# A change to a kernel

A Trainium2 kernel in Tile. Each change is traced through the code before it is run; then its result is given, and at the end why.

## The inputs

The reference program's inputs, by name, type and shape:

~~~text
x: float32 [16, 256, 256]
ctx_1024: float32 [16, 77, 256]
L0_attn_w_qkv: float32 [768, 256]
L0_attn_w_out: float32 [256, 256]
L0_attn_b_out: float32 [256]
L0_xattn_Wq: float32 [256, 256]
L0_xattn_bq: float32 [256]
L0_xattn_Wk: float32 [256, 256]
L0_xattn_bk: float32 [256]
L0_xattn_Wv: float32 [256, 256]
L0_xattn_bv: float32 [256]
L0_ffn_ln1_weight: float32 [256]
L0_ffn_ln1_bias: float32 [256]
L0_ffn_ln2_weight: float32 [256]
L0_ffn_ln2_bias: float32 [256]
L0_ffn_qkv_weight: float32 [384, 256]
L0_ffn_proj_weight: float32 [256, 256]
L0_ffn_router_weight: float32 [8, 256]
L0_ffn_moe_w1: float32 [8, 256, 512]
L0_ffn_moe_w2: float32 [8, 512, 256]
~~~

## The kernel

This version passes the check below.

~~~python
from contextlib import ExitStack
import concourse.bass as bass
import concourse.tile as tile
from concourse import mybir
from concourse.ap import dram_disjoint_views
from concourse.masks import make_identity
from concourse._compat import with_exitstack
FP = mybir.dt.float32
AF = mybir.ActivationFunctionType
ALU = mybir.AluOpType
AX = mybir.AxisListType
PSUM = bass.MemoryType.PSUM
P = 128
S = 16
N = 256
D = 256
NT = N // P
NC = D // P
H = 16
HD = D // H
G = 4
R = H // G
CTX = 77
NE = 8
FF = 512
NF = FF // P
HH = 8
KVW = P + HH
EPS = 1e-5
TURNS = (12, 4)
STEP = 2
DT = STEP * NT
BULK = 400
START_LAG = 2
END_LAG = 3
WE = NC * FF + NF * D
FP_I = mybir.dt.int32
def picks(n, d):
    def until(d):
        pairs = 2 * N * STEP * (d + 1)
        if d == n // STEP - 1:
            return (pairs + NE * (P - 1)) // P
        return max(0, -(-(pairs - NE * (P - 1)) // P))
    return until(d) - (until(d - 1) if d else 0)
@with_exitstack
def decoder_kernel(
    ctx: ExitStack,
    tc: tile.TileContext,
    x: bass.AP,
    ctxT: bass.AP,
    w_qkvT: bass.AP,
    w_outT: bass.AP,
    wqT: bass.AP,
    wkT: bass.AP,
    wvT: bass.AP,
    w_qkv3T: bass.AP,
    w_projT: bass.AP,
    w_routerT: bass.AP,
    cols: bass.AP,
    rows: bass.AP,
    w1: bass.AP,
    w2: bass.AP,
    out: bass.AP,
):
    nc = tc.nc
    const = ctx.enter_context(tc.tile_pool(name="const", bufs=1))
    io = ctx.enter_context(tc.tile_pool(name="io", bufs=2))
    one = ctx.enter_context(tc.tile_pool(name="one", bufs=1))
    two = ctx.enter_context(tc.tile_pool(name="two", bufs=2))
    small = ctx.enter_context(tc.tile_pool(name="small", bufs=3))
    hpool = ctx.enter_context(tc.tile_pool(name="hpool", bufs=2))
    ps_a = ctx.enter_context(tc.tile_pool(name="ps_a", bufs=2, space=PSUM))
    ps_k = ctx.enter_context(tc.tile_pool(name="ps_k", bufs=1, space=PSUM))
    ps_b = ctx.enter_context(tc.tile_pool(name="ps_b", bufs=1, space=PSUM))
    ps_e = ctx.enter_context(tc.tile_pool(name="ps_e", bufs=4, space=PSUM))
    def chunked(src, width, name):
        t = const.tile([P, src.shape[0] // P, width], FP, name=name)
        nc.sync.dma_start(out=t, in_=src.rearrange("(c p) o -> p c o", p=P))
        return t
    def load_x(b):
        t = io.tile([P, NT, D], FP, tag="xb", name=f"xb_{b}")
        nc.sync.dma_start(out=t, in_=x[b].rearrange("(t p) d -> p t d", p=P))
        return t
    def load_context(b0):
        t = two.tile([P, NC, 2 * CTX], FP, tag="ct", name=f"ct_{b0}")
        nc.sync.dma_start(
            out=t, in_=ctxT[:, b0 * CTX : (b0 + 2) * CTX].rearrange("(c p) n -> p c n", p=P)
        )
        return t
    x_next = [load_x(0)]
    wqkv_sb = chunked(w_qkvT, 3 * D, "wqkv_sb")
    rows_sb = const.tile([P, 2, D], FP, name="rows_sb")
    nc.sync.dma_start(out=rows_sb, in_=rows.partition_broadcast(P))
    wout_sb = chunked(w_outT, D, "wout_sb")
    cols_sb = const.tile([P, 6, NC], FP, name="cols_sb")
    nc.sync.dma_start(out=cols_sb, in_=cols)
    ct_next = [load_context(0)]
    wk_sb = chunked(wkT, D, "wk_sb")
    wv_sb = chunked(wvT, D, "wv_sb")
    wq_sb = chunked(wqT, D, "wq_sb")
    x_next.append(load_x(1))
    wqkv3_sb = chunked(w_qkv3T, D + 2 * G * HD, "wqkv3_sb")
    wproj_sb = chunked(w_projT, D, "wproj_sb")
    wr_sb = chunked(w_routerT, NE, "wr_sb")
    we_sb = const.tile([P, NE * WE], FP, name="we_sb")
    for e in range(NE):
        lo = e * WE
        nc.sync.dma_start(
            out=we_sb[:, lo : lo + NC * FF].rearrange("p (c f) -> p c f", c=NC),
            in_=w1[e].rearrange("(c p) f -> p c f", p=P),
        )
        nc.sync.dma_start(
            out=we_sb[:, lo + NC * FF : lo + WE].rearrange("p (c d) -> p c d", c=NF),
            in_=w2[e].rearrange("(c p) d -> p c d", p=P),
        )
    b_out, bv = rows_sb[:, 0, :], rows_sb[:, 1, :]
    bq, bk, ln1_w, ln1_b, ln2_w, ln2_b = (cols_sb[:, i, :] for i in range(6))
    ident = const.tile([P, P], FP, name="ident")
    make_identity(nc, ident)
    neg_half = const.tile([P, 4], FP, name="neg_half")
    nc.gpsimd.memset(neg_half, -0.5)
    bd = const.tile([P, KVW], FP, name="bd")
    nc.gpsimd.memset(bd, 1.0)
    for lo, width, pat in ((0, P, [[-HD, HH], [0, HD]]), (P, HH, [[-HD, HH]])):
        v = bd[:, lo : lo + width]
        if len(pat) == 2:
            v = v.rearrange("p (h m) -> p h m", m=HD)
        nc.gpsimd.affine_select(
            out=v, in_=v, pattern=pat, compare_op=ALU.is_ge, fill=0.0, base=0, channel_multiplier=1
        )
        nc.gpsimd.affine_select(
            out=v,
            in_=v,
            pattern=[[-s, n] for s, n in pat],
            compare_op=ALU.is_ge,
            fill=0.0,
            base=HD - 1,
            channel_multiplier=-1,
        )
    before = const.tile([P, NE, NE], FP, name="before")
    nc.gpsimd.memset(before, 1.0)
    nc.gpsimd.affine_select(
        out=before,
        in_=before,
        pattern=[[1, NE], [-1, NE]],
        compare_op=ALU.is_gt,
        fill=0.0,
        base=0,
        channel_multiplier=0,
    )
    earlier = const.tile([P, P], FP, name="earlier")
    ones = const.tile([P, P], FP, name="ones")
    nc.gpsimd.memset(ones, 1.0)
    nc.gpsimd.affine_select(
        out=earlier, in_=ones, pattern=[[1, P]], compare_op=ALU.is_gt, fill=0.0, base=0, channel_multiplier=-1
    )
    n_picks = max(picks(n, d) for n in TURNS for d in range(n // STEP))
    count_i = const.tile([P, max(n_picks, NE)], FP_I, name="count_i")
    nc.gpsimd.iota(count_i, pattern=[[1, max(n_picks, NE)]], base=0, channel_multiplier=0)
    count = const.tile([P, max(n_picks, NE)], FP, name="count")
    nc.vector.tensor_copy(count, count_i)
    region, slots_in, slots_out, scatters, first_slot, pad_slot = [], [], [], [], [], []
    for u, n in enumerate(TURNS):
        blocks = n * N // P + 1
        region.append(blocks)
        shape = [(NE * blocks + 2) * P, D]
        slots_in.append(tc.dram_tile(shape, FP, name=f"slots_in_{u}"))
        slots_out.append(tc.dram_tile(shape, FP, name=f"slots_out_{u}"))
        scatters.append(dram_disjoint_views(slots_in[u], 2 * NT * n + NE))
        for lst, rise in ((first_slot, 0), (pad_slot, 1)):
            ti = const.tile([P, NE], FP_I, name=f"slot_i_{u}_{rise}")
            nc.gpsimd.iota(ti, pattern=[[blocks * P, NE]], base=0, channel_multiplier=rise)
            tf = const.tile([P, NE], FP, name=f"slot_f_{u}_{rise}")
            nc.vector.tensor_copy(tf, ti)
            lst.append(tf)
    residual = tc.dram_tile([S, N, D], FP, name="residual")
    def clear_slots(x1):
        zeros = hpool.tile([P, FF], FP, tag="h", name="zeros")
        nc.vector.tensor_scalar(zeros, x1.rearrange("p t d -> p (t d)"), 0.0, None, ALU.mult)
        for u, blocks in enumerate(region):
            stand_in = slots_in[u][NE * blocks * P :, :].rearrange("(p r) d -> p (r d)", p=P)
            nc.scalar.dma_start(out=stand_in, in_=zeros)
            rows_of = slots_out[u].rearrange("(p r) d -> p (r d)", p=P)
            rows_of = rows_of.rearrange("p (k m) -> p k m", m=FF)
            k = rows_of.shape[1]
            nc.scalar.dma_start(out=rows_of, in_=zeros.unsqueeze(1).to_broadcast([P, k, FF]))
    at_all = const.tile([P, S * NT, 2], FP_I, name="at_all")
    ws_all = const.tile([P, S * NT, NE], FP, name="ws_all")
    v1 = const.tile([P, NT, NC, KVW], FP, name="v1")
    nc.gpsimd.memset(v1[:, :, :, P:], 1.0)
    k_all = const.tile([P, NT, G, S, HD], FP, name="k_all")
    v_all = const.tile([P, NT, G, HD, S], FP, name="v_all")
    def transposed(ps, src, name):
        pt = ps.tile([P, NC, N], FP, tag="pm", name=f"pt_{name}")
        for c in range(NC):
            for t in range(NT):
                nc.tensor.transpose(pt[:, c, bass.ts(t, P)], src[:, t, bass.ts(c, P)], ident)
        return pt
    def transposed_sb(ps, src, name):
        pt = transposed(ps, src, name)
        t = one.tile([P, NC, N], FP, tag="tTb" if ps is ps_b else "tTa", name=f"tT_{name}")
        nc.scalar.copy(t, pt)
        return t
    def project(dst, lhsT, rhs):
        for c in range(NC):
            nc.tensor.matmul(dst, lhsT=lhsT(c), rhs=rhs(c), start=(c == 0), stop=(c == NC - 1))
    def normalized(dst, src, nt, name):
        st = small.tile([P, 4, 6], FP, tag="bn_st", name=f"st_{name}")
        mv = small.tile([P, 4, 2], FP, tag="bn_mv", name=f"mv_{name}")
        for t in range(nt):
            nc.vector.bn_stats(st[:, t, :], src[:, t, :])
            nc.vector.bn_aggr(mv[:, t, :], st[:, t, :])
        rstd = small.tile([P, 4], FP, tag="rstd", name=f"rstd_{name}")
        nc.gpsimd.tensor_scalar(rstd[:, :nt], mv[:, :nt, 1], EPS, None, ALU.add)
        nc.gpsimd.tensor_tensor(rstd[:, :nt], rstd[:, :nt], neg_half[:, :nt], ALU.pow)
        shift = small.tile([P, 4], FP, tag="shift", name=f"shift_{name}")
        nc.vector.scalar_tensor_tensor(
            shift[:, :nt], mv[:, :nt, 0], -1.0, rstd[:, :nt], ALU.mult, ALU.mult
        )
        for t in range(nt):
            nc.scalar.activation(
                dst[:, t, :],
                src[:, t, :],
                AF.Identity,
                bias=shift[:, t : t + 1],
                scale=rstd[:, t : t + 1],
            )
    def elu_plus_one(dst, src, name):
        e = two.tile([P, N * NC], FP, tag="elu", name=f"elu_{name}")
        e = e[:, : src.free_size()]
        if len(src.shape) == 3:
            e = e.rearrange("p (a b) -> p a b", b=src.shape[2])
        nc.scalar.activation(e, src, AF.Relu, scale=-1.0)
        nc.scalar.activation(e, e, AF.Exp, scale=-1.0)
        nc.vector.scalar_tensor_tensor(dst, src, 0.0, e, ALU.max, ALU.add)
    def linear_attention(b, xb):
        xT = transposed_sb(ps_a, xb, f"x_{b}")
        pq = ps_a.tile([P, NC, N], FP, tag="pm", name=f"pq_{b}")
        for j in range(NC):
            project(pq[:, j, :], lambda c: wqkv_sb[:, c, bass.ts(j, P)], lambda c: xT[:, c, :])
        q = one.tile([P, NC, N], FP, tag="q1", name=f"q1_{b}")
        elu_plus_one(q, pq, f"q_{b}")
        k = one.tile([P, NT, D], FP, tag="k1", name=f"k1_{b}")
        v = v1
        for t in range(NT):
            pkv = ps_a.tile([P, 2 * D], FP, tag="pm", name=f"pkv_{b}_{t}")
            project(pkv, lambda c: xT[:, c, bass.ts(t, P)], lambda c: wqkv_sb[:, c, D:])
            elu_plus_one(k[:, t, :], pkv[:, :D], f"k_{b}_{t}")
            nc.scalar.copy(v[:, t, :, :P], pkv[:, D:].rearrange("p (j m) -> p j m", m=P))
        pkv = ps_a.tile([P, NC, KVW], FP, tag="pm", name=f"pks_{b}")
        for j in range(NC):
            for t in range(NT):
                nc.tensor.matmul(
                    pkv[:, j, :],
                    lhsT=k[:, t, bass.ts(j, P)],
                    rhs=v[:, t, j, :],
                    start=(t == 0),
                    stop=(t == NT - 1),
                )
        kv = one.tile([P, NC, KVW], FP, tag="kv", name=f"kv_{b}")
        nc.vector.tensor_tensor(kv, pkv, bd.unsqueeze(1).to_broadcast([P, NC, KVW]), ALU.mult)
        attn = one.tile([P, NT, D], FP, tag="attna", name=f"attn_{b}")
        for t in range(NT):
            pn = ps_a.tile([P, NC, KVW], FP, tag="pm", name=f"pn_{b}_{t}")
            for j in range(NC):
                nc.tensor.matmul(
                    pn[:, j, :], lhsT=q[:, j, bass.ts(t, P)], rhs=kv[:, j, :], start=True, stop=True
                )
            z = small.tile([P, NC, HH], FP, tag="z", name=f"z_{b}_{t}")
            nc.vector.tensor_scalar(z, pn[:, :, P:], 1e-6, None, ALU.add)
            nc.vector.reciprocal(z, z)
            nc.vector.tensor_tensor(
                attn[:, t, :].rearrange("p (j h m) -> p j h m", j=NC, m=HD),
                pn[:, :, :P].rearrange("p j (h m) -> p j h m", m=HD),
                z.unsqueeze(3).to_broadcast([P, NC, HH, HD]),
                ALU.mult,
            )
        yield
        aT = transposed_sb(ps_a, attn, f"a1_{b}")
        po = ps_a.tile([P, NT, D], FP, tag="pm", name=f"po1_{b}")
        for t in range(NT):
            project(po[:, t, :], lambda c: aT[:, c, bass.ts(t, P)], lambda c: wout_sb[:, c, :])
        y = one.tile([P, NT, D], FP, tag="x1", name=f"x1_{b}")
        nc.gpsimd.tensor_tensor(y, xb, b_out.unsqueeze(1).to_broadcast([P, NT, D]), ALU.add)
        nc.vector.tensor_tensor(y, po, y, ALU.add)
        normalized(y, y, NT, f"n1_{b}")
        return y
    def context_keys(b0, ct):
        pk = ps_a.tile([P, NC, 2 * CTX], FP, tag="pm", name=f"pk_{b0}")
        kT = two.tile([P, NC, 2 * CTX], FP, tag="kT", name=f"kT_{b0}")
        for j in range(NC):
            project(pk[:, j, :], lambda c: wk_sb[:, c, bass.ts(j, P)], lambda c: ct[:, c, :])
        for j in range(NC):
            nc.vector.tensor_scalar(kT[:, j, :], pk[:, j, :], bk[:, j : j + 1], None, ALU.add)
        return kT
    def cross_attention(b, x1, ct, kT):
        own = bass.ts(b % 2, CTX)
        pv = ps_a.tile([P, D], FP, tag="pm", name=f"pv_{b}")
        project(pv[:CTX, :], lambda c: ct[:, c, own], lambda c: wv_sb[:, c, :])
        v = one.tile([P, D], FP, tag="v2", name=f"v2_{b}")
        nc.vector.tensor_tensor(v[:CTX, :], pv[:CTX, :], bv[:CTX, :], ALU.add)
        xT = transposed_sb(ps_a, x1, f"x1_{b}")
        pq = ps_a.tile([P, NC, N], FP, tag="pm", name=f"pq2_{b}")
        for j in range(NC):
            project(pq[:, j, :], lambda c: wq_sb[:, c, bass.ts(j, P)], lambda c: xT[:, c, :])
        q = one.tile([P, NC, N], FP, tag="q2", name=f"q2_{b}")
        for j in range(NC):
            nc.scalar.activation(q[:, j, :], pq[:, j, :], AF.Identity, bias=bq[:, j : j + 1])
        psc = ps_a.tile([P, NT, CTX], FP, tag="pm", name=f"psc_{b}")
        for t in range(NT):
            project(psc[:, t, :], lambda c: q[:, c, bass.ts(t, P)], lambda c: kT[:, c, own])
        nmax = small.tile([P, NT], FP, tag="nmax", name=f"nmax_{b}")
        nc.vector.tensor_reduce(nmax, psc, AX.X, ALU.max, negate=True)
        p = one.tile([P, NT, CTX], FP, tag="p2", name=f"p2_{b}")
        total = small.tile([P, NT], FP, tag="total", name=f"total_{b}")
        for t in range(NT):
            nc.scalar.activation(
                p[:, t, :],
                psc[:, t, :],
                AF.Exp,
                bias=nmax[:, t : t + 1],
                accum_out=total[:, t : t + 1],
            )
        nc.vector.reciprocal(total, total)
        yield
        pt = ps_a.tile([P, NT, P], FP, tag="pm", name=f"ptp_{b}")
        for t in range(NT):
            nc.tensor.transpose(pt[:CTX, t, :], p[:, t, :], ident)
        pT = one.tile([P, NT, P], FP, tag="pT", name=f"pT_{b}")
        nc.scalar.copy(pT[:CTX], pt[:CTX])
        pa = ps_a.tile([P, NT, D], FP, tag="pm", name=f"pa_{b}")
        for t in range(NT):
            nc.tensor.matmul(pa[:, t, :], lhsT=pT[:CTX, t, :], rhs=v[:CTX, :], start=True, stop=True)
        y = two.tile([P, NT, D], FP, tag="x2", bufs=3, name=f"x2_{b}")
        for t in range(NT):
            nc.vector.scalar_tensor_tensor(
                y[:, t, :], pa[:, t, :], total[:, t : t + 1], x1[:, t, :], ALU.mult, ALU.add
            )
        normalized(y, y, NT, f"n2_{b}")
        return y
    def product(a, b, shape, name):
        n = shape[2] * shape[3]
        pr = two.tile([P, R * S * HD], FP, tag="prod", name=name)
        pr = pr[:, : R * n].rearrange("p (r i j) -> p r i j", r=R, j=shape[3])
        nc.vector.tensor_tensor(pr, a.to_broadcast(shape), b.to_broadcast(shape), ALU.mult)
        return pr
    def score_views(sc, n):
        sc = sc.rearrange("p t h s -> p (t h s)")[:, : NT * H * n]
        sc4 = sc.rearrange("p (t h n) -> p t h n", t=NT, n=n)
        return sc, sc4, sc.rearrange("p (a n) -> p a n", n=n)
    def scores(s, x2):
        n = s + 1
        y = one.tile([P, NT, D], FP, tag="yk", name=f"y3_{s}")
        normalized(y, x2, NT, f"n3_{s}")
        pt = transposed(ps_k, y, f"n3_{s}")
        xT = one.tile([P, NC, N], FP, tag="tTk", name=f"tT_n3_{s}")
        for c in range(NC):
            nc.scalar.activation(
                xT[:, c, :],
                pt[:, c, :],
                AF.Identity,
                bias=ln1_b[:, c : c + 1],
                scale=ln1_w[:, c : c + 1],
            )
        q = one.tile([P, NT, D], FP, tag="q3", name=f"q3_{s}")
        for t in range(NT):
            pq = ps_k.tile([P, D + 2 * G * HD], FP, tag="pm", name=f"pq3_{s}_{t}")
            project(pq, lambda c: xT[:, c, bass.ts(t, P)], lambda c: wqkv3_sb[:, c, :])
            nc.scalar.mul(q[:, t, :], pq[:, :D], 1.0 / HD**0.5)
            for kv, lo in ((k_all[:, t, :, s, :], D), (v_all[:, t, :, :, s], D + G * HD)):
                nc.scalar.copy(kv, pq[:, lo : lo + G * HD].rearrange("p (g d) -> p g d", d=HD))
        yield
        sc = two.tile([P, NT, H, S], FP, tag="sc", name=f"sc_{s}")
        _, sc4, _ = score_views(sc, n)
        for t in range(NT):
            with tc.high_priority(offset=-BULK):
                for g in range(G):
                    hs = slice(g * R, (g + 1) * R)
                    qh = q[:, t, g * R * HD : (g + 1) * R * HD].rearrange("p (r d) -> p r d", d=HD)
                    pr = product(
                        qh.unsqueeze(2),
                        k_all[:, t, g, :n, :].unsqueeze(1),
                        [P, R, n, HD],
                        f"qk_{s}_{t}_{g}",
                    )
                    nc.vector.tensor_reduce(sc4[:, t, hs, :], pr, AX.X, ALU.add)
            yield
        return sc
    def values(s, x2, sc):
        n = s + 1
        sc, sc4, sc3 = score_views(sc, n)
        mx = small.tile([P, NT * H], FP, tag="mx", name=f"mx_{s}")
        nc.vector.tensor_reduce(mx, sc3, AX.X, ALU.max)
        nc.vector.tensor_tensor(
            sc3, sc3, mx.unsqueeze(2).to_broadcast([P, NT * H, n]), ALU.subtract
        )
        nc.scalar.activation(sc, sc, AF.Exp)
        total = small.tile([P, NT * H], FP, tag="total3", name=f"total3_{s}")
        nc.vector.tensor_reduce(total, sc3, AX.X, ALU.add)
        nc.vector.reciprocal(total, total)
        yield
        attn = one.tile([P, NT, D], FP, tag="attnb", name=f"attn3_{s}")
        attn4 = attn.rearrange("p t (h d) -> p t h d", d=HD)
        with tc.high_priority(offset=-BULK):
            for t, g in ((t, g) for t in range(NT) for g in range(G)):
                hs = slice(g * R, (g + 1) * R)
                pr = product(
                    sc4[:, t, hs, :].unsqueeze(2),
                    v_all[:, t, g, :, :n].unsqueeze(1),
                    [P, R, HD, n],
                    f"pv_{s}_{t}_{g}",
                )
                nc.vector.tensor_reduce(attn4[:, t, hs, :], pr, AX.X, ALU.add)
        attn3 = attn.rearrange("p t (h d) -> p (t h) d", d=HD)
        nc.vector.tensor_tensor(
            attn3, attn3, total.unsqueeze(2).to_broadcast([P, NT * H, HD]), ALU.mult
        )
        yield
        aT = transposed_sb(ps_b, attn, f"a3_{s}")
        po = ps_b.tile([P, NT, D], FP, tag="pm", name=f"po3_{s}")
        for t in range(NT):
            project(po[:, t, :], lambda c: aT[:, c, bass.ts(t, P)], lambda c: wproj_sb[:, c, :])
        h = two.tile([P, NT, D], FP, tag="y4", bufs=STEP + 2, name=f"y4_{s}")
        nc.vector.tensor_tensor(h, po, x2, ALU.add)
        return h
    def router(xT, top, hot, name):
        gate = small.tile([P, NT, NE], FP, tag="gates", name=f"gates_{name}")
        pl = ps_b.tile([P, NT, NE], FP, tag="pm", name=f"pl_{name}")
        for t in range(NT):
            project(pl[:, t, :], lambda c: xT[:, c, bass.ts(t, P)], lambda c: wr_sb[:, c, :])
        nmax = small.tile([P, NT], FP, tag="nmax", name=f"nmaxg_{name}")
        nc.vector.tensor_reduce(nmax, pl, AX.X, ALU.max, negate=True)
        total = small.tile([P, NT], FP, tag="total", name=f"totalg_{name}")
        for t in range(NT):
            nc.scalar.activation(
                gate[:, t, :],
                pl[:, t, :],
                AF.Exp,
                bias=nmax[:, t : t + 1],
                accum_out=total[:, t : t + 1],
            )
        nc.vector.reciprocal(total, total)
        nc.vector.tensor_tensor(gate, gate, total.unsqueeze(2).to_broadcast([P, NT, NE]), ALU.mult)
        idx = small.tile([P, NT, NE], mybir.dt.uint32, tag="idx", name=f"idx_{name}")
        for t in range(NT):
            nc.vector.max(top[:, t, :], gate[:, t, :])
            nc.vector.max_index(idx[:, t, :], top[:, t, :], gate[:, t, :])
        idx_f = small.tile([P, NT, 2], FP, tag="idx_f", name=f"idx_f_{name}")
        nc.vector.tensor_copy(idx_f, idx[:, :, :2])
        for t in range(NT):
            shape = [P, 2, NE]
            nc.vector.tensor_tensor(
                hot[:, t, :, :],
                count[:, :NE].unsqueeze(1).to_broadcast(shape),
                idx_f[:, t, :].unsqueeze(2).to_broadcast(shape),
                ALU.is_equal,
            )
    def dispatch(u, d, b0, y4, hot, state):
        name = f"{u}_{d}"
        n, blocks = TURNS[u], region[u]
        ending = d == n // STEP - 1
        grid = [P, DT, NE]
        m = one.tile(grid, FP, tag="dm", name=f"dm_{name}")
        nc.vector.tensor_tensor(m, hot[:, :, 0, :], hot[:, :, 1, :], ALU.add)
        cm = two.tile([P, DT + 1, NE], FP, tag="dcm", name=f"dcm_{name}")
        if d:
            nc.vector.tensor_copy(cm[:, 0, :], state["cm"][:, DT, :])
        else:
            nc.vector.memset(cm[:, 0, :], 0.0)
        for t in range(DT):
            nc.vector.tensor_tensor(cm[:, t + 1, :], cm[:, t, :], m[:, t, :], ALU.add)
        pc = ps_b.tile([P, DT + 1, NE], FP, tag="pm", name=f"pc_{name}")
        nc.tensor.matmul(pc, lhsT=ones, rhs=cm, start=True, stop=False)
        nc.tensor.matmul(pc[:, :DT, :], lhsT=earlier, rhs=m, start=False, stop=True)
        slot = one.tile(grid, FP, tag="slot", name=f"slot_{name}")
        nc.vector.tensor_tensor(
            slot, pc[:, :DT, :], first_slot[u].unsqueeze(1).to_broadcast(grid), ALU.add
        )
        of = one.tile([P, DT, 2, NE], FP, tag="of", name=f"of_{name}")
        nc.vector.tensor_tensor(of, hot, slot.unsqueeze(2).to_broadcast([P, DT, 2, NE]), ALU.mult)
        at_f = small.tile([P, DT, 2], FP, tag="at_f", name=f"at_f_{name}")
        nc.vector.tensor_reduce(at_f, of, AX.X, ALU.add)
        at = at_all[:, b0 * NT : b0 * NT + DT, :]
        nc.vector.tensor_copy(at, at_f)
        total = small.tile([P, NE], FP, tag="cnt_f", name=f"cnt_f_{name}")
        nc.vector.tensor_copy(total, pc[:, DT, :])
        for t in range(DT):
            for i in range(2):
                nc.gpsimd.indirect_dma_start(
                    out=scatters[u][2 * (d * DT + t) + i],
                    out_offset=bass.IndirectOffsetOnAxis(ap=at[:, t, i : i + 1], axis=0),
                    in_=y4[t // NT][:, t % NT, :],
                    in_offset=None,
                )
        if ending:
            pad = small.tile([P, NE], FP_I, tag="pad", name=f"pad_{name}")
            nc.vector.tensor_tensor(pad, total, pad_slot[u], ALU.add)
            for e in range(NE):
                nc.gpsimd.indirect_dma_start(
                    out=scatters[u][2 * NT * n + e],
                    out_offset=bass.IndirectOffsetOnAxis(ap=pad[:, e : e + 1], axis=0),
                    in_=y4[e % STEP][:, e // STEP % NT, :],
                    in_offset=None,
                )
        k = picks(n, d)
        cnt = small.tile([P, NE], FP_I, tag="cnt", name=f"cnt_{name}")
        nc.vector.tensor_scalar(cnt, total, float(P - 1 if ending else 0), None, ALU.add)
        nc.vector.tensor_scalar(cnt, cnt, 7, None, ALU.logical_shift_right)
        free = small.tile([P, NE], FP, tag="free", name=f"free_{name}")
        if d:
            run = state["run"]
            nc.vector.tensor_tensor(free, cnt, run, ALU.subtract)
        else:
            run = small.tile([P, NE], FP, tag="run", name=f"run0_{name}")
            nc.vector.memset(run, 0.0)
            nc.vector.tensor_copy(free, cnt)
        sq = small.tile([P, NE, NE], FP, tag="sq", name=f"sq_{name}")
        nc.vector.tensor_tensor(sq, before, free.unsqueeze(1).to_broadcast([P, NE, NE]), ALU.mult)
        prior = small.tile([P, NE], FP, tag="prior", name=f"prior_{name}")
        nc.vector.tensor_reduce(prior, sq, AX.X, ALU.add)
        until = small.tile([P, NE], FP, tag="until", name=f"until_{name}")
        nc.vector.tensor_tensor(until, prior, free, ALU.add)
        shape = [P, k, NE]
        past = one.tile([P, n_picks, NE], FP, tag="past", name=f"past_{name}")[:, :k, :]
        nc.vector.tensor_tensor(
            past,
            count[:, :k].unsqueeze(2).to_broadcast(shape),
            until.unsqueeze(1).to_broadcast(shape),
            ALU.is_ge,
        )
        who = small.tile([P, n_picks], FP, tag="who", name=f"who_{name}")[:, :k]
        nc.vector.tensor_reduce(who, past, AX.X, ALU.add)
        nc.vector.tensor_tensor(
            past,
            count[:, :NE].unsqueeze(1).to_broadcast(shape),
            who.unsqueeze(2).to_broadcast(shape),
            ALU.is_equal,
        )
        shift = small.tile([P, NE], FP, tag="shift_b", name=f"shift_b_{name}")
        nc.vector.tensor_tensor(shift, run, prior, ALU.subtract)
        nc.vector.tensor_tensor(past, past, shift.unsqueeze(1).to_broadcast(shape), ALU.mult)
        row = small.tile([P, n_picks], FP, tag="row", name=f"row_{name}")[:, :k]
        nc.vector.tensor_reduce(row, past, AX.X, ALU.add)
        nc.vector.scalar_tensor_tensor(row, who, float(blocks), row, ALU.mult, ALU.add)
        nc.vector.tensor_tensor(row, row, count[:, :k], ALU.add)
        row_i = two.tile([P, n_picks], FP_I, tag="row_i", name=f"row_i_{name}")[:, :k]
        nc.vector.tensor_scalar(row_i, row, float(NE * blocks), float(P), ALU.min, ALU.mult)
        col = two.tile([P, n_picks], FP_I, tag="col", name=f"col_{name}")[:, :k]
        nc.vector.tensor_scalar(col, who, float(NE - 1), float(WE), ALU.min, ALU.mult)
        if not ending:
            took = small.tile([P, NE], FP, tag="took", name=f"took_{name}")
            nc.vector.tensor_scalar(took, prior, -1.0, float(k), ALU.mult, ALU.add)
            nc.vector.scalar_tensor_tensor(took, took, 0.0, free, ALU.max, ALU.min)
            ran = small.tile([P, NE], FP, tag="run", name=f"run_{name}")
            nc.vector.tensor_tensor(ran, run, took, ALU.add)
            state["run"], state["cm"] = ran, cm
        return k, row_i, col
    def attentions():
        for b in range(S):
            if b % 2 == 0:
                ct = ct_next.pop()
                if b + 2 < S:
                    ct_next.append(load_context(b + 2))
                kT = context_keys(b, ct)
            xb = x_next.pop(0)
            if b + 2 < S:
                x_next.append(load_x(b + 2))
            x1 = yield from linear_attention(b, xb)
            if b == 0:
                clear_slots(x1)
            yield
            x2s[b] = yield from cross_attention(b, x1, ct, kT)
            yield
    def scoring():
        for b in range(S):
            scored[b] = yield from scores(b, x2s[b])
            yield
    def routed():
        turns = [(u, i) for u, n in enumerate(TURNS) for i in range(n)]
        state = {}
        for b, (u, i) in enumerate(turns):
            if i % STEP == 0:
                y4 = []
                hot = two.tile([P, DT, 2, NE], FP, tag="hot", name=f"hot_{b}")
            x2 = x2s[b]
            y = yield from values(b, x2, scored.pop(b))
            nc.gpsimd.tensor_tensor(x2, x2, y, ALU.add)
            nc.sync.dma_start(out=residual[b].rearrange("(t p) d -> p t d", p=P), in_=x2)
            y4.append(y)
            normalized(y, y, NT, f"n4_{b}")
            yield
            pt = transposed(ps_b, y, f"n4_{b}")
            xT = one.tile([P, NC, N], FP, tag="tTb", name=f"tT_n4_{b}")
            for c in range(NC):
                nc.scalar.activation(
                    xT[:, c, :],
                    pt[:, c, :],
                    AF.Identity,
                    bias=ln2_b[:, c : c + 1],
                    scale=ln2_w[:, c : c + 1],
                )
            ts = slice(i % STEP * NT, (i % STEP + 1) * NT)
            router(xT, ws_all[:, b * NT : (b + 1) * NT, :], hot[:, ts, :, :], f"{b}")
            if i % STEP == STEP - 1:
                d = i // STEP
                chosen = dispatch(u, d, b - STEP + 1, y4, hot, state)
                rest = combined(b + 1 - TURNS[u], b + 1, u) if i == TURNS[u] - 1 else None
                dispatched.append((experts(u, d, *chosen), chosen[0], rest))
            yield
    def experts(u, d, k, row, col):
        most = NE * region[u] * P
        for b0 in range(0, k, 2):
            pair = range(b0, min(b0 + 2, k))
            px, xT, off, ph, h, pt, hT, po = ({} for _ in range(8))
            g = f"{u}_{d}"
            for b in pair:
                xs = hpool.tile([P, D], FP, tag="xs", bufs=4, name=f"xs_{g}_{b}")
                r = nc.sync.value_load(row[0:1, b : b + 1], min_val=0, max_val=most)
                nc.sync.dma_start(out=xs, in_=slots_in[u][bass.ds(r, P), :])
                px[b] = ps_e.tile([P, NC, P], FP, tag="pe", name=f"px_{g}_{b}")
                for c in range(NC):
                    nc.tensor.transpose(px[b][:, c, :], xs[:, bass.ts(c, P)], ident)
                xT[b] = hpool.tile([P, NC, P], FP, tag="xsT", name=f"xsT_{g}_{b}")
                for c in range(NC):
                    nc.scalar.activation(
                        xT[b][:, c, :],
                        px[b][:, c, :],
                        AF.Identity,
                        bias=ln2_b[:, c : c + 1],
                        scale=ln2_w[:, c : c + 1],
                    )
            for b in pair:
                off[b] = nc.tensor.value_load(col[0:1, b : b + 1], min_val=0, max_val=(NE - 1) * WE)
                ph[b] = ps_e.tile([P, FF], FP, tag="pe", name=f"ph_{g}_{b}")
                project(
                    ph[b], lambda c: xT[b][:, c, :], lambda c: we_sb[:, bass.ds(off[b] + c * FF, FF)]
                )
            for b in pair:
                h[b] = hpool.tile([P, FF], FP, tag="h", name=f"h_{g}_{b}")
                nc.scalar.activation(h[b], ph[b], AF.Gelu_apprx_tanh)
            for b in pair:
                pt[b] = ps_e.tile([P, NF, P], FP, tag="pe", name=f"phT_{g}_{b}")
                for f in range(NF):
                    nc.tensor.transpose(pt[b][:, f, :], h[b][:, bass.ts(f, P)], ident)
                hT[b] = hpool.tile([P, NF, P], FP, tag="hT", name=f"hT_{g}_{b}")
                nc.scalar.copy(hT[b], pt[b])
            for b in pair:
                po[b] = ps_e.tile([P, D], FP, tag="pe", name=f"po_{g}_{b}")
                for f in range(NF):
                    nc.tensor.matmul(
                        po[b],
                        lhsT=hT[b][:, f, :],
                        rhs=we_sb[:, bass.ds(off[b] + (NC * FF + f * D), D)],
                        start=(f == 0),
                        stop=(f == NF - 1),
                    )
                ys = hpool.tile([P, D], FP, tag="ys", name=f"ys_{g}_{b}")
                nc.scalar.copy(ys, po[b])
                r = nc.sync.value_load(row[0:1, b : b + 1], min_val=0, max_val=most)
                nc.sync.dma_start(out=slots_out[u][bass.ds(r, P), :], in_=ys)
            yield
    def combined(b0, b1, u):
        for b in range(b0, b1):
            acc = two.tile([P, NT, D], FP, tag="res", name=f"res_{b}")
            nc.sync.dma_start(out=acc, in_=residual[b].rearrange("(t p) d -> p t d", p=P))
            for t in range(NT):
                for i in range(2):
                    r = hpool.tile([P, D], FP, tag="r", name=f"r_{b}_{t}_{i}")
                    j = b * NT + t
                    nc.gpsimd.indirect_dma_start(
                        out=r,
                        out_offset=None,
                        in_=slots_out[u],
                        in_offset=bass.IndirectOffsetOnAxis(ap=at_all[:, j, i : i + 1], axis=0),
                    )
                    nc.vector.scalar_tensor_tensor(
                        acc[:, t, :], r, ws_all[:, j, i : i + 1], acc[:, t, :], ALU.mult, ALU.add
                    )
            normalized(acc, acc, NT, f"n5_{b}")
            nc.sync.dma_start(out=out[b].rearrange("(t p) d -> p t d", p=P), in_=acc)
            yield
    x2s, scored, dispatched, ending = {}, {}, [], []
    first, second, third = attentions(), scoring(), routed()
    while 0 not in x2s:
        next(first)
    while 0 not in scored:
        next(second)
        next(first)
    running, done, due = [], None, 0.0
    while done != S or running or ending:
        if done != S:
            done = next(third, S)
            next(second, None)
            next(first, None)
        for work, k, rest in dispatched:
            running.append([work, -(-k // 2) / (4 * STEP), START_LAG, rest])
        dispatched.clear()
        for job in running:
            job[2] -= 1
        if running and (running[0][2] < 0 or done == S):
            due += sum(job[1] for job in running if job[2] < 0)
            while running and (due >= 1 or done == S):
                due -= 1
                if next(running[0][0], S) == S:
                    rest = running.pop(0)[3]
                    if rest is not None:
                        ending.append([rest, END_LAG])
                if done == S:
                    break
        for e in ending:
            e[1] -= 1
        if ending and (ending[0][1] < 0 or (done == S and not running)):
            if next(ending[0][0], S) == S:
                ending.pop(0)
def kernel(**inputs):
    import numpy as np
    import concourse.bacc as bacc
    from concourse.bass_utils import run_bass_kernel_spmd
    a = {name: np.asarray(v) for name, v in inputs.items()}
    def turned(name):
        return np.ascontiguousarray(a[name].T)
    arrays = {
        "x": np.ascontiguousarray(a["x"]),
        "ctxT": np.ascontiguousarray(a["ctx_1024"].reshape(S * CTX, D).T),
        "w_qkvT": turned("L0_attn_w_qkv"),
        "w_outT": turned("L0_attn_w_out"),
        "wqT": turned("L0_xattn_Wq"),
        "wkT": turned("L0_xattn_Wk"),
        "wvT": turned("L0_xattn_Wv"),
        "w_qkv3T": turned("L0_ffn_qkv_weight"),
        "w_projT": turned("L0_ffn_proj_weight"),
        "w_routerT": turned("L0_ffn_router_weight"),
        "cols": np.ascontiguousarray(
            np.stack(
                [
                    a[name].reshape(NC, P).T
                    for name in (
                        "L0_xattn_bq",
                        "L0_xattn_bk",
                        "L0_ffn_ln1_weight",
                        "L0_ffn_ln1_bias",
                        "L0_ffn_ln2_weight",
                        "L0_ffn_ln2_bias",
                    )
                ],
                axis=1,
            )
        ),
        "rows": np.stack([a["L0_attn_b_out"], a["L0_xattn_bv"]]),
        "w1": np.ascontiguousarray(a["L0_ffn_moe_w1"]),
        "w2": np.ascontiguousarray(a["L0_ffn_moe_w2"]),
    }
    nc = bacc.Bacc("TRN2", target_bir_lowering=False, num_devices=1)
    ins = [
        nc.dram_tensor(f"in_{name}", v.shape, mybir.dt.from_np(v.dtype), kind="ExternalInput").ap()
        for name, v in arrays.items()
    ]
    out = nc.dram_tensor("out", (S, N, D), FP, kind="ExternalOutput").ap()
    with tile.TileContext(nc) as tc:
        decoder_kernel(tc, *ins, out)
    r = run_bass_kernel_spmd(nc, [{f"in_{name}": v for name, v in arrays.items()}], core_ids=[0])
    return r.results[0]["out"]
~~~

## The check

Each version is built for the chip and then run in the instruction-level simulator with its race detector on. The run must end, and the outputs must be finite and agree with the reference within bounds. A version can fail by a data race, a semaphore race, a deadlock, NaN or inf, wrong values, a read of memory that it has not written, or a refusal by the build. The simulator fills memory that was never written with NaN and refuses most reads of bytes that still belong to an earlier tile. Tile gives a tile its slot at its first write; tiles of one tag take their slots in the order in which the code first writes them, while other ready work may be reordered; a deadlock over slots is found when the kernel is built.

## Change 1, to the kernel above

~~~diff
--- before.py
+++ after.py
@@ -70,9 +70,10 @@
     small = ctx.enter_context(tc.tile_pool(name="small", bufs=3))
     hpool = ctx.enter_context(tc.tile_pool(name="hpool", bufs=2))
     ps_a = ctx.enter_context(tc.tile_pool(name="ps_a", bufs=2, space=PSUM))
+    ps_x = ctx.enter_context(tc.tile_pool(name="ps_x", bufs=1, space=PSUM))
     ps_k = ctx.enter_context(tc.tile_pool(name="ps_k", bufs=1, space=PSUM))
     ps_b = ctx.enter_context(tc.tile_pool(name="ps_b", bufs=1, space=PSUM))
-    ps_e = ctx.enter_context(tc.tile_pool(name="ps_e", bufs=4, space=PSUM))
+    ps_e = ctx.enter_context(tc.tile_pool(name="ps_e", bufs=3, space=PSUM))
     def chunked(src, width, name):
         t = const.tile([P, src.shape[0] // P, width], FP, name=name)
         nc.sync.dma_start(out=t, in_=src.rearrange("(c p) o -> p c o", p=P))
@@ -198,7 +199,7 @@
         return pt
     def transposed_sb(ps, src, name):
         pt = transposed(ps, src, name)
-        t = one.tile([P, NC, N], FP, tag="tTb" if ps is ps_b else "tTa", name=f"tT_{name}")
+        t = one.tile([P, NC, N], FP, tag=f"tT{ps.name}", name=f"tT_{name}")
         nc.scalar.copy(t, pt)
         return t
     def project(dst, lhsT, rhs):
@@ -247,6 +248,7 @@
             project(pkv, lambda c: xT[:, c, bass.ts(t, P)], lambda c: wqkv_sb[:, c, D:])
             elu_plus_one(k[:, t, :], pkv[:, :D], f"k_{b}_{t}")
             nc.scalar.copy(v[:, t, :, :P], pkv[:, D:].rearrange("p (j m) -> p j m", m=P))
+        yield
         pkv = ps_a.tile([P, NC, KVW], FP, tag="pm", name=f"pks_{b}")
         for j in range(NC):
             for t in range(NT):
@@ -280,13 +282,13 @@
         po = ps_a.tile([P, NT, D], FP, tag="pm", name=f"po1_{b}")
         for t in range(NT):
             project(po[:, t, :], lambda c: aT[:, c, bass.ts(t, P)], lambda c: wout_sb[:, c, :])
-        y = one.tile([P, NT, D], FP, tag="x1", name=f"x1_{b}")
+        y = two.tile([P, NT, D], FP, tag="x1", name=f"x1_{b}")
         nc.gpsimd.tensor_tensor(y, xb, b_out.unsqueeze(1).to_broadcast([P, NT, D]), ALU.add)
         nc.vector.tensor_tensor(y, po, y, ALU.add)
         normalized(y, y, NT, f"n1_{b}")
         return y
     def context_keys(b0, ct):
-        pk = ps_a.tile([P, NC, 2 * CTX], FP, tag="pm", name=f"pk_{b0}")
+        pk = ps_x.tile([P, NC, 2 * CTX], FP, tag="pm", name=f"pk_{b0}")
         kT = two.tile([P, NC, 2 * CTX], FP, tag="kT", name=f"kT_{b0}")
         for j in range(NC):
             project(pk[:, j, :], lambda c: wk_sb[:, c, bass.ts(j, P)], lambda c: ct[:, c, :])
@@ -295,18 +297,19 @@
         return kT
     def cross_attention(b, x1, ct, kT):
         own = bass.ts(b % 2, CTX)
-        pv = ps_a.tile([P, D], FP, tag="pm", name=f"pv_{b}")
+        pv = ps_x.tile([P, D], FP, tag="pm", name=f"pv_{b}")
         project(pv[:CTX, :], lambda c: ct[:, c, own], lambda c: wv_sb[:, c, :])
         v = one.tile([P, D], FP, tag="v2", name=f"v2_{b}")
         nc.vector.tensor_tensor(v[:CTX, :], pv[:CTX, :], bv[:CTX, :], ALU.add)
-        xT = transposed_sb(ps_a, x1, f"x1_{b}")
-        pq = ps_a.tile([P, NC, N], FP, tag="pm", name=f"pq2_{b}")
+        xT = transposed_sb(ps_x, x1, f"x1_{b}")
+        pq = ps_x.tile([P, NC, N], FP, tag="pm", name=f"pq2_{b}")
         for j in range(NC):
             project(pq[:, j, :], lambda c: wq_sb[:, c, bass.ts(j, P)], lambda c: xT[:, c, :])
         q = one.tile([P, NC, N], FP, tag="q2", name=f"q2_{b}")
         for j in range(NC):
             nc.scalar.activation(q[:, j, :], pq[:, j, :], AF.Identity, bias=bq[:, j : j + 1])
-        psc = ps_a.tile([P, NT, CTX], FP, tag="pm", name=f"psc_{b}")
+        yield
+        psc = ps_x.tile([P, NT, CTX], FP, tag="pm", name=f"psc_{b}")
         for t in range(NT):
             project(psc[:, t, :], lambda c: q[:, c, bass.ts(t, P)], lambda c: kT[:, c, own])
         nmax = small.tile([P, NT], FP, tag="nmax", name=f"nmax_{b}")
@@ -323,14 +326,15 @@
             )
         nc.vector.reciprocal(total, total)
         yield
-        pt = ps_a.tile([P, NT, P], FP, tag="pm", name=f"ptp_{b}")
+        pt = ps_x.tile([P, NT, P], FP, tag="pm", name=f"ptp_{b}")
         for t in range(NT):
             nc.tensor.transpose(pt[:CTX, t, :], p[:, t, :], ident)
         pT = one.tile([P, NT, P], FP, tag="pT", name=f"pT_{b}")
         nc.scalar.copy(pT[:CTX], pt[:CTX])
-        pa = ps_a.tile([P, NT, D], FP, tag="pm", name=f"pa_{b}")
+        pa = ps_x.tile([P, NT, D], FP, tag="pm", name=f"pa_{b}")
         for t in range(NT):
             nc.tensor.matmul(pa[:, t, :], lhsT=pT[:CTX, t, :], rhs=v[:CTX, :], start=True, stop=True)
+        yield
         y = two.tile([P, NT, D], FP, tag="x2", bufs=3, name=f"x2_{b}")
         for t in range(NT):
             nc.vector.scalar_tensor_tensor(
@@ -555,21 +559,23 @@
             nc.vector.tensor_tensor(ran, run, took, ALU.add)
             state["run"], state["cm"] = ran, cm
         return k, row_i, col
-    def attentions():
+    def beginning():
+        for b in range(S):
+            xb = x_next.pop(0)
+            if b + 2 < S:
+                x_next.append(load_x(b + 2))
+            x1s[b] = yield from linear_attention(b, xb)
+            if b == 0:
+                clear_slots(x1s[b])
+            yield
+    def crossing():
         for b in range(S):
             if b % 2 == 0:
                 ct = ct_next.pop()
                 if b + 2 < S:
                     ct_next.append(load_context(b + 2))
                 kT = context_keys(b, ct)
-            xb = x_next.pop(0)
-            if b + 2 < S:
-                x_next.append(load_x(b + 2))
-            x1 = yield from linear_attention(b, xb)
-            if b == 0:
-                clear_slots(x1)
-            yield
-            x2s[b] = yield from cross_attention(b, x1, ct, kT)
+            x2s[b] = yield from cross_attention(b, x1s[b], ct, kT)
             yield
     def scoring():
         for b in range(S):
@@ -590,7 +596,7 @@
             normalized(y, y, NT, f"n4_{b}")
             yield
             pt = transposed(ps_b, y, f"n4_{b}")
-            xT = one.tile([P, NC, N], FP, tag="tTb", name=f"tT_n4_{b}")
+            xT = one.tile([P, NC, N], FP, tag=f"tT{ps_b.name}", name=f"tT_n4_{b}")
             for c in range(NC):
                 nc.scalar.activation(
                     xT[:, c, :],
@@ -679,19 +685,18 @@
             normalized(acc, acc, NT, f"n5_{b}")
             nc.sync.dma_start(out=out[b].rearrange("(t p) d -> p t d", p=P), in_=acc)
             yield
-    x2s, scored, dispatched, ending = {}, {}, [], []
-    first, second, third = attentions(), scoring(), routed()
-    while 0 not in x2s:
-        next(first)
-    while 0 not in scored:
-        next(second)
-        next(first)
+    x1s, x2s, scored, dispatched, ending = {}, {}, {}, [], []
+    strands = [beginning(), crossing(), scoring(), routed()]
+    for n, made in enumerate((x1s, x2s, scored)):
+        while 0 not in made:
+            for strand in strands[n::-1]:
+                next(strand)
     running, done, due = [], None, 0.0
     while done != S or running or ending:
         if done != S:
-            done = next(third, S)
-            next(second, None)
-            next(first, None)
+            for strand in strands[::-1]:
+                if next(strand, S) == S and strand is strands[-1]:
+                    done = S
         for work, k, rest in dispatched:
             running.append([work, -(-k // 2) / (4 * STEP), START_LAG, rest])
         dispatched.clear()
~~~

### Trace

1. The hunks, in order:
 - Pools: a new PSUM pool `ps_x` with one buffer; `ps_e` goes from four buffers to three.
 - `transposed_sb`: the SBUF tag becomes `f"tT{ps.name}"`, so `ps_a`, `ps_x` and `ps_b` each have a tag in `one`.
 - `linear_attention`: a `yield` before `pks`; `x1` moves from `one` (one slot) to `two` (two slots).
 - `context_keys`, `cross_attention`: all PSUM tiles move to `ps_x`; two new `yield`s, after `q2` and after `pa`.
 - `attentions` is split into `beginning` (makes `x1s[b]`) and `crossing` (makes `x2s[b]`).
 - `routed`: the `xT` tag is renamed to match `ps_b`.
 - Driver: four strands are stepped in reverse order, with a staged warm-up.

2. PSUM banks. Each tile is at most 2 KiB per partition: `[P, NC, N]` is 512 fp32, `pkv` 512, `pc` 5*8. The pools sum to 2 + 1 + 1 + 1 + 3 = 8, and the Trainium skill's page on PSUM gives 8 banks per partition. It fits exactly.

3. `ps_e` with three slots. First writes for a pair run px0, px1, ph0, ph1, phT0, phT1, po0, po1. px0 is freed by the activations into `xsT`, so ph1 takes its bank. phT0 needs a bank after ph0 has been read by Gelu into `h`. No reader of an early tile waits for a later `pe` tile. This closes. SBUF growth is 2 KiB for the second `x1` slot and 2 KiB for the added `tT` tag, which is small.

4. `ps_x` with one slot. The order per batch is (pk), pv, pt_x1, pq2, psc, ptp, pa. Each is drained into SBUF (`kT`, `v2`, `tT`, `q2`, `p2`, `pT`, `x2`) by instructions that need no later `ps_x` tile. On its own this chain closes. Only `pa` is drained after a `yield`, into the `x2` slot.

5. Does every Python read find its key? `x1s[b]` is read by `crossing` at its step 4b+1, and `beginning` starts three steps ahead and needs only three steps per batch. `x2s` and `scored` keep their staged start. No KeyError.

6. Step counts per batch, from the `yield`s. `beginning`: after `v1`, after `attn`, after `x1`: 3. `crossing`: after `q2`, after `total`, after `pa`, after `x2`: 4. `scoring`: after qkv, two in the t loop, one at the end: 4. `routed`: two in `values`, one after `n4`, one at the end: 4. `beginning` therefore outruns the rest. How far, against two `x1` slots?

7. Positions. Warm-up for x1 takes 3 `beginning` steps. Warm-up for x2 takes 4 rounds: `crossing` at 4, `beginning` at 7. Warm-up for `scored` takes 4 more: `scoring` at 4, `crossing` at 8, `beginning` at 11. In main round r the code order is `routed` step r, `scoring` step 4+r, `crossing` step 8+r, `beginning` step 11+r.
 - `x1_b` and its `normalized(y, y, NT, f"n1_{b}")` are in `beginning` step 3b+3, so r = 3b-8.
 - The last read of `x1_{b-2}` is the `scalar_tensor_tensor` into `x2_{b-2}`, in `crossing` step 4(b-2)+4, so r = 4b-12.

8. First trips: b = 2, 3 and 4 have the last read no later in the code than the write of `x1_b` (b = 4: both r = 4, with `crossing` first). For b = 5 the write is at r = 7 and the read at r = 8. The write of `x1_5` must wait for work that is later in the code. That alone is not a cycle, since other ready work may be moved ahead; `x2_3` needs `pa_3` and the slot of `x2_0`, whose last use is at r = 3. b = 5 closes.

9. Does the wait become a cycle through a shared tag? `normalized` uses `bn_st`, `bn_mv`, `rstd` and `shift` in `small` for n1, n2, n3, n4 and n5 alike. `nmax` and `total` in `small` are shared between `cross_attention` and `router`. First writes within a tag follow code order, whatever slots are free.

10. Take b = 10:
 - `n1_10` is at r = 22 (`beginning` step 33). Its `nc.vector.bn_stats(st[:, t, :], src[:, t, :])` reads `x1_10`.
 - `x1_10` takes the slot of `x1_8` (two slots), so it waits for the `x2_8` instruction reading `x1[:, t, :]`, `crossing` step 36, r = 28.
 - That instruction needs `pa_8`, hence `p2_8`, hence `bias=nmax[:, t : t + 1]` of `nmax_8`, written in `crossing` step 34, r = 26.
 - `nmax_8` has tag `nmax`. The code writes `nmaxg_5` of `router` before it, in `routed` step 4*5+4 = 24, r = 24.
 - `nmaxg_5` reduces `pl`, which needs `xT` from `transposed(ps_b, y, "n4_5")`, which reads y after `normalized(y, y, NT, "n4_5")`.
 - `n4_5` is in `routed` step 23, r = 23. Its `bn_st` tile is first written after that of `n1_10` at r = 22.
 The chain returns to `n1_10`: `bn_st` of n1_10 → `x1_10` → release of `x1_8` → `nmax_8` → `nmaxg_5` → n4_5 → `bn_st` of n1_10.

11. Could a smaller b already close it? For b = 9, `n1_9` is at r = 19, and `n4_4` is `routed` step 19, also r = 19; `routed` is stepped before `beginning`, so `n4_4` comes first and no cycle arises by that path. For b = 10 the order flips by one round. S is 16, so b = 10 is reached. For the last, b = 15, `n1_15` is at r = 37 and `n4_10` at r = 43: the lead only grows.

12. Could freedom in the schedule avoid it? Three `bn_st` slots do not help, because the edge is the order of first writes rather than lack of a slot. The edge between `nmaxg_5` and `nmax_8` is of the same kind; every other edge is a data dependence or the two-slot release. No reordering removes an edge. In the old kernel `linear_attention` and `cross_attention` alternated in one generator, so `x2_8` preceded `x1_10` in the code and this edge could not point backwards.

13. Remaining places. `v1`, `q1`, `k1`, `kv`, `attna` are used by `beginning` alone, in order. The readers of `zeros` and of the cleared slots are unchanged. `ps.name` rests on an attribute of the pool object that is not printed; the pools are all created with `name=`. No data race is suggested, as Tile sets the waits.

14. Weighing: the cycle at batch 10 follows from fixed code order and holds on every schedule, and it is met while the build allocates slots, before any value is computed. The forecast is a deadlock over the `x1` slots, through the shared `bn_st` and `nmax` tags.

Verdict before the run: it deadlocks (chance of passing: 6 in 100).

### Result

The version deadlocked.

~~~text
DeadlockException: Deadlock detected!
Tile res_2_8782 (needed by I-8783, InstDMACopy from kernel.py::671) is waiting for a slot of tag 'res' of pool 'two' (bufs=2); all of that tag's slots are held by res_0_8554, res_1_8619.
Tile ct_12_4382 (needed by I-4383, InstDMACopy from kernel.py::87) is waiting for a slot of tag 'ct' of pool 'two' (bufs=2); all of that tag's slots are held by ct_10_3205, ct_8_2197.
Tile x1_10_2807 (needed by I-2808, InstTensorTensor from kernel.py::286) is waiting for a slot of tag 'x1' of pool 'two' (bufs=2); all of that tag's slots are held by x1_8_2138, x1_9_2452.
Tile xb_12_2514 (needed by I-2515, InstDMACopy from kernel.py::83) is waiting for a slot of tag 'xb' of pool 'io' (bufs=2); all of that tag's slots are held by xb_10_1897, xb_11_2227.
If the tiles on a line above must be live at the same time, raise bufs= for their tag or give some of them another tag.
  line 764, in kernel: with tile.TileContext(nc) as tc:
~~~

## Trying a fix

Steps 6 to 12 found this. `x1_10_2807`, waiting for `x1_8_2138` and `x1_9_2452`, is step 10's edge; `res`, `ct` and `xb` stall behind it. A repair can stop the drift: a fourth step per batch for `beginning` does, whereas more slots only postpone it.

~~~diff
--- before.py
+++ after.py
@@ -242,4 +242,5 @@
         q = one.tile([P, NC, N], FP, tag="q1", name=f"q1_{b}")
         elu_plus_one(q, pq, f"q_{b}")
+        yield
         k = one.tile([P, NT, D], FP, tag="k1", name=f"k1_{b}")
         v = v1
~~~

All four strands now take four steps per batch. `x1_b` is written at r = 4b-8 and `x1_{b-2}` is last read at r = 4b-12, so two slots suffice. `crossing` step 4b+1 finds `beginning` at exactly 4b+4, where `x1s[b]` is set: tight, but enough. `total` lives over two `yield`s with one router tile between, inside three slots. No memory is added. A value or race fault hidden by the deadlock remains the small risk. Chance of passing: 90 in 100.

The patched version passed the check.

The run confirms that the added `yield` suffices; the patched version was not run on a chip. The patch cures the fault and gives up the growing lead of `beginning`.

By the rounds alone, the first try's "more slots only postpone it" is false for this kernel. S is 16, and with five `x1` slots 4(b-5)-4 is at most 3b-8 up to b = 16, but three more slots of 2 KiB do not fit in SBUF beside the other tiles. That `res` and `ct` stall behind `x1_10` is likely, not printed.

## Why change 1 failed

The deciding rule comes from the check's text: tiles of one tag are first written in code order, and a slot is taken at the first write. A wait for a slot that points forward in the code is harmless alone; it deadlocks once data dependences, slot waits and fixed first-write orders together lead back from the awaited read to the waiting tile.

In the original kernel one generator made both `x1` and `x2`, and the single `x1` slot was always read for the last time before the next batch's write.

On a chip. The build stops while the instructions are being ordered, so no program exists and nothing reaches a chip.

The trace in hindsight. Steps 6, 7 and 10 decided it. Recounted, their rounds 22, 23, 24, 26 and 28 hold, and step 11 is right that at b = 9 `n4_4` shares round 19 and comes first.

The message adds `x1_9`, the holder of the other slot. It does not print the `bn_st` and `nmax` links, which rest on code order. The build reached instruction ordering, which settles step 13's doubt over `ps.name`. The patched version passed, so no second fault lay behind the deadlock in this check.

To carry over. When one generator is split into strands that are stepped together, count the yields per batch of each and compare, up to the last batch, the round of each tile's write with that of the last read that frees its slot. Where the write drifts ahead, look for tags shared between strands, since their fixed first-write order can close a cycle.
